# A change to a kernel

A Trainium2 kernel in Tile. Each change is traced through the code before it is run; then its result is given, and at the end why.

## The inputs

From the reference program:

~~~python
kernel_name = 'mk_xattn_ffn_d4_seqx_r8_cc85b9'
~~~

The reference program's inputs, by name, type and shape:

~~~text
x: float32 [32, 64, 128]
ctx_1024: float32 [32, 64, 128]
mask_Bx1xSxS2_ik0: int32 [32, 1, 64, 64]
L0_ffn_w1: float32 [512, 128]
L0_ffn_conv_w: float32 [512, 1, 3]
L0_ffn_conv_b: float32 [512]
L0_ffn_w2: float32 [128, 512]
L1_xattn_Wk: float32 [128, 128]
L1_xattn_Wq: float32 [128, 128]
L1_xattn_Wv: float32 [128, 128]
L1_xattn_Wu: float32 [128, 128]
L1_xattn_bu: float32 [128]
L1_ffn_Wg: float32 [128, 8]
L1_ffn_bg: float32 [8]
L1_ffn_W1: float32 [8, 128, 512]
L1_ffn_b1: float32 [8, 512]
L1_ffn_W2: float32 [8, 512, 128]
L1_ffn_b2: float32 [8, 128]
L2_xattn_Wq: float32 [16, 128, 8]
L2_xattn_Wk: float32 [16, 128, 8]
L2_xattn_Wv: float32 [16, 128, 8]
L2_xattn_Wo: float32 [128, 128]
L2_xattn_bo: float32 [128]
L2_ffn_phi: float32 [128, 64, 32]
L2_ffn_W: float32 [64, 128, 128]
L2_ffn_b: float32 [64, 128]
L3_xattn_Wq: float32 [128, 128]
L3_xattn_bq: float32 [128]
L3_xattn_Wk: float32 [128, 128]
L3_xattn_bk: float32 [128]
L3_xattn_Wv: float32 [128, 128]
L3_xattn_bv: float32 [128]
L3_xattn_Wo: float32 [128, 128]
L3_xattn_bo: float32 [128]
L3_ffn_proj_w: float32 [6, 128]
L3_ffn_anchors: float32 [6, 6]
L3_ffn_routing_temp: float32 []
L3_ffn_w1: float32 [6, 128, 64]
L3_ffn_w2: float32 [6, 64, 128]
~~~

## The kernel

This version passes the check below. Parts that the changes do not touch are left out, as marked.

~~~python
from contextlib import ExitStack
import concourse.bass as bass
import concourse.tile as tile
from concourse import mybir
from concourse._compat import with_exitstack
F32 = mybir.dt.float32
BF16 = mybir.dt.bfloat16
I32 = mybir.dt.int32
U32 = mybir.dt.uint32
AF = mybir.ActivationFunctionType
ALU = mybir.AluOpType
AX = mybir.AxisListType
P = 128
B, S, D = 32, 64, 128
NT = B * S // P
NG = 4
TG = NT // NG
# ... lines 18 to 22 left out
Z_LT, Z_I, Z_J, Z_K, Z_T, Z_P, Z_END = 0, 128, 256, 280, 288, 304, 305
R_BU, R_BO2, R_BO3, R_BG, R_AN, R_RT, R_END = 0, 128, 256, 384, 392, 428, 429
def _bc(ap, axis, n):
    u = ap.unsqueeze(axis)
    shape = list(u.shape)
    shape[axis] = n
    return u.to_broadcast(shape)
@with_exitstack
def tile_layers(ctx: ExitStack, tc: tile.TileContext, io, out):
    nc = tc.nc
    keep = ctx.enter_context(tc.tile_pool(name="keep", bufs=1, reuse_waits="tile"))
    small = ctx.enter_context(tc.tile_pool(name="small", bufs=4, reuse_waits="tile"))
    work = ctx.enter_context(tc.tile_pool(name="work", bufs=2, reuse_waits="tile"))
    dram = ctx.enter_context(tc.tile_pool(name="dram", bufs=1, space=bass.MemoryType.DRAM))
    ps_stack = ctx.enter_context(ExitStack())
    pools = [
        ps_stack.enter_context(tc.tile_pool(name=n, bufs=k, space=bass.MemoryType.PSUM, reuse_waits="tile"))
        for n, k in (("psb", 2), ("psm", 4))
    ]
    def bank(name):
        if len(pools) == 1:
            return banks2(name)[:, :512]
        return pools[1].tile([P, 512], F32, tag="m", name=name)
# ... lines 46 to 67 left out
    rows = keep.tile([P, R_END], F32, name="rows")
    vec = keep.tile([P, V_END], F32, name="vec")
    wat = keep.tile([P, 12, D], F32, name="wat")
    pe_at = [None]
    ident = con[:, C_ID : C_ID + P]
    ones = keep.tile([P, P], F32, name="ones")
# ... lines 74 to 115 left out
    def transposed(tiles, name):
        ps = bank(f"{name}_T")
        for t, a in enumerate(tiles):
            nc.tensor.transpose(ps[:, t * P : (t + 1) * P], a, ident)
        return ps
# ... lines 121 to 123 left out
        ps = transposed([xl[:, t, :] for t in range(TG)], f"{name}{g}")
# ... lines 125 to 127 left out
    def add_to(g, ps):
        nc.vector.tensor_tensor(
            X[g].rearrange("p t d -> p (t d)"), X[g].rearrange("p t d -> p (t d)"), ps, ALU.add
        )
# ... lines 132 to 141 left out
    f0 = f0_stack.enter_context(tc.tile_pool(name="f0p", bufs=1, side="right", reuse_waits="tile"))
# ... lines 143 to 149 left out
    half1 = {}
# ... lines 151 to 158 left out
    def l1_keys(g, cq, pool):
        ps = banks2(f"kv{g}")
# ... lines 161 to 171 left out
        ps = transposed(
            [ks[:, 2 * a : 2 * a + 2].rearrange("p h q u -> p (h q u)") for a in range(4)], f"kv{g}"
        )
        psv = ps.rearrange("p (a k b) -> p a k b", a=4, b=8)
        for h in range(2):
            half = slice(h * 64, h * 64 + 64)
# ... lines 178 to 180 left out
    def l1_scores(p, qs):
        sc = banks2(f"s1_{p}")
        for t2 in range(2):
            for h in range(2):
                for b2 in range(2):
                    half = slice(h * 64, h * 64 + 64)
                    b = 4 * (p % 2) + 2 * t2 + b2
                    pe_at[0] = nc.tensor.matmul(
                        sc[b2 * 64 : b2 * 64 + 64, h * 512 + t2 * 256 : h * 512 + t2 * 256 + 256],
                        qs[half, b, :],
                        kb1[p // 2][half, b].rearrange("p h m -> p (h m)"),
                        start=True,
                        stop=True,
                    )
        return sc.rearrange("p (n m) -> p n m", m=S)
    def l1_less(sc, pool, tag, name):
        mx = small.tile([P, 16], F32, tag="sm_x", name=f"{name}_x")
        nc.vector.tensor_reduce(mx, sc, AX.X, ALU.max)
        e = pool.tile([P, 16, S], F32, tag=tag, name=name)
        nc.vector.tensor_tensor(e, sc, _bc(mx, 2, S), ALU.subtract)
        return e
    def l1_turn(eT, e, h, name):
        ef = e.rearrange("p n m -> p (n m)")
        ps = transposed([ef[:, (4 * h + k) * P : (4 * h + k + 1) * P] for k in range(4)], name)
        nc.scalar.copy(eT[:, h].rearrange("p t a r -> p (t a r)"), ps)
# ... lines 206 to 216 left out
    def second_steps(pool):
        vt, sc_, e_, eT_, po_, o_ = {}, {}, {}, {}, {}, {}
        def load(g):
            vt[g] = pool.tile([P, 8, S], F32, tag="l1_vt", name=f"vt{g}", bufs=3)
            l1_load(vt[g], v_dram[g])
        def scores(p):
            sc_[p] = l1_scores(p, vt[p // 2])
        def largest(p):
            e_[p] = l1_less(sc_.pop(p), pool, "l1_ve", f"ve{p}")
        def expo(p):
            nc.scalar.activation(e_[p], e_[p], AF.Exp, scale=0.25)
        def turn(p):
            eT_[p] = pool.tile([P, 2, 2, 2, P], F32, tag="l1_veT", name=f"veT{p}", bufs=1)
            for h in range(2):
                l1_turn(eT_[p], e_[p], h, f"vt{p}_{h}")
        def values(p):
            ps = bank(f"vo{p}")
            for t2 in range(2):
                l1_values(ps, 2 * p + t2, eT_[p])
            po_[p] = pool.tile([P, 272], F32, tag="l1_vp", name=f"vo{p}")
            nc.scalar.copy(po_[p], ps[:, :272])
        def divide(p):
            g = p // 2
            if p % 2 == 0:
                o_[g] = pool.tile([P, TG, D], F32, tag="l1_vo", name=f"vo{g}", bufs=1)
            po = po_.pop(p).rearrange("p (n k) -> p n k", k=17)
# ... lines 243 to 245 left out
            nc.vector.tensor_tensor(o, po[:, :, :16], _bc(rz, 2, 16), ALU.mult)
        def project(g):
            ps = transposed([o_[g][:, t, :] for t in range(TG)], f"vp{g}")
            oT = work.tile([P, 512], F32, tag="oT", name=f"vp{g}_oT")
# ... lines 250 to 258 stand in the diff
        return lambda *todo: [f(p) for n, *ps in todo for f in steps if f.__name__ == n for p in ps]
    kd = {(ly, g): dram.tile([P, 512], F32, name=f"kd{ly}_{g}") for ly in (2, 3) for g in range(NG)}
    vd = {(ly, g): dram.tile([P, 8 * 8 * 18], F32, name=f"vd{ly}_{g}") for ly in (2, 3) for g in range(NG)}
    def keys16(ly, g, pool, vb):
        at = 1 + 4 * (ly - 1)
        cT = ctxT[:, g * 512 : (g + 1) * 512]
        ps = bank(f"a{ly}k{g}")
        nc.tensor.matmul(ps, wat[:, at, :], cT, start=True, stop=True)
        ks = pool.tile([P, 512], F32, tag=("l1_ks", "l1_vs")[g % 2], name=f"a{ly}kT{g}", bufs=1)
        if ly == 2:
            nc.scalar.copy(ks, ps)
        else:
            nc.scalar.activation(ks, ps, AF.Identity, bias=vec[:, V_BK : V_BK + 1])
        nc.scalar.dma_start(kd[ly, g], ks)
        for q in range(2):
            ps = bank(f"a{ly}v{g}_{q}")
            for b in range(4):
                c = (4 * q + b) * S
                for h in range(2):
                    nc.tensor.matmul(
                        ps[h * 64 : h * 64 + 64, b * D : (b + 1) * D],
                        cT[:, c : c + S],
                        wat[:, at + 1, :],
                        start=True,
                        stop=True,
                    )
            psv = ps.rearrange("p (b a h k) -> p b a h k", b=4, a=8, h=2)
            for h in range(2):
                half = slice(h * 64, h * 64 + 64)
                nc.scalar.copy(vb[half, 4 * q : 4 * q + 4, :, h, :8], psv[half, :, :, h, :])
        nc.scalar.dma_start(vd[ly, g], vb.rearrange("p b a h k -> p (b a h k)"))
# ... lines 290 to 293 left out
    cb3 = f0.tile([3, 512], BF16, name="cb3")
    w2q = f0.tile([P, 512], BF16, name="w2q")
    def mean_abs(name, pool):
# ... lines 297 to 299 left out
        nc.vector.tensor_reduce(s, w, AX.X, ALU.add, apply_absolute_value=True)
        ps = bank(f"{name}_p")
        nc.tensor.matmul(ps[:, :1], ones, s, start=True, stop=True)
        return w, ps
    def quantised(name, w, ps, q):
# ... lines 305 to 308 left out
        step = f0.tile([P, 1], F32, name=f"{name}_st")
        nc.vector.reciprocal(step, sc)
        nc.vector.tensor_scalar(w, w, sc, ROUND, ALU.mult, ALU.add)
        nc.vector.tensor_scalar(w, w, -ROUND, 1.0, ALU.add, ALU.min)
        nc.vector.tensor_scalar(q if q is not None else w, w, -1.0, None, ALU.max)
        return w, step
    def load_conv0():
        nc.sync.dma_start(
            w1k.rearrange("p k f -> p (k f)"), io["conv"][:, : 3 * 512].to_broadcast([P, 3 * 512])
        )
        return lambda w1: nc.gpsimd.tensor_tensor(w1k, w1k, _bc(w1, 1, 3), ALU.mult)
# ... lines 320 to 332 stand in the diff
        rc = small.tile([P, TG], F32, tag="q_r", name=f"{name}_r")
        nc.vector.reciprocal(rc, m)
        s = small.tile([P, TG], F32, tag="q_s", name=f"{name}_s")
        nc.vector.tensor_scalar(s, rc, 127.0, None, ALU.mult)
# ... lines 337 to 353 left out
    def tokens0(g):
        xq, s1, st1 = token_scales(g)
        for t in range(TG):
            nc.scalar.activation(
                xq[:, t, :], xq[:, t, :], AF.Identity, bias=round_c, scale=s1[:, t : t + 1]
            )
            nc.vector.tensor_scalar(
# ... lines 361 to 368 stand in the diff
        nc.scalar.copy(xp[:, 1], psv)
        nc.scalar.copy(xp[:, 2, :, : S - 1], psv[:, :, 1:])
        return xp
    with tc.tile_pool(name="dtw", bufs=1, reuse_waits="tile") as dp:
        db_stack = ExitStack()
        db = db_stack.enter_context(tc.tile_pool(name="dtwb", bufs=2, reuse_waits="tile"))
        vb16 = dp.tile([P, 8, 8, 2, 9], F32, name="vb16")
        at = dp.tile([B, S + 1], F32, name="at")
        nc.gpsimd.memset(at[:, S:], float(S - 1))
        nc.gpsimd.memset(at[:, 0:1], 0.0)
# ... lines 379 to 384 stand in the diff
        rw = dp.tile([P, 16, S], F32, name="rw")
        nc.sync.dma_start(rw.rearrange("p i j -> p (i j)"), io["rw"].to_broadcast([P, 16 * S]))
        nc.sync.dma_start(wat, io["wat"].rearrange("p (w e) -> p w e", e=D))
        nc.sync.dma_start(rows, io["rows"].to_broadcast([P, R_END]))
        nc.sync.dma_start(vec, io["vec"])
        cqs = []
        for k, tag in enumerate(("tb", "tc")):
            cq = dp.tile([P, 2, 4, P], F32, tag=tag, name=f"cq{k}")
# ... lines 393 to 398 left out
        for v in (vb1.rearrange("p b a h k -> p (b a h k)"), vb16.rearrange("p b a h k -> p (b a h k)")):
            n = v.shape[1] // P
            nc.scalar.activation(
                v.rearrange("p (n q) -> p n q", q=P), _bc(ones, 1, n), AF.Copy, scale=0.0
            )
        for h in range(2):
            half = slice(h * 64, h * 64 + 64)
            for v, b, a, k, x in ((vb1, B, 4, 16, 2.0), (vb16, 8, 8, 8, 1.0)):
                nc.scalar.activation(
                    v[half, :, :, h, k:],
                    ones[half, : b * a].rearrange("p (b a k) -> p b a k", a=a, k=1),
                    AF.Copy,
                    scale=x,
                )
# ... lines 413 to 419 stand in the diff
            psv = d2ps[h].rearrange("p (t j) -> p t j", j=S)
            csq = db.tile([P, 512], F32, tag="csq", name=f"csq{g}", bufs=2)
            cT = ctxT[:, g * 512 : (g + 1) * 512]
# ... lines 423 to 425 left out
            xm = db.tile([P, 512], F32, tag="xm", name=f"xm{g}")
            nc.scalar.activation(xm, pt, AF.Copy, scale=-2.0)
            xsq = db.tile([P, 512], F32, tag="xsq", name=f"xsq{g}", bufs=1)
            nc.scalar.activation(xsq, pt, AF.Square)
            for r in range(2):
                nc.tensor.matmul(
                    psv[r * 64 : r * 64 + 64, q * TG : (q + 1) * TG, :],
                    ones[:, :64],
# ... lines 434 to 437 left out
            for b in range(8):
# ... lines 439 to 444 left out
                nc.tensor.matmul(
                    dst, csq[:, b * S : (b + 1) * S], ones[:, :S], start=False, stop=b >= 6
                )
        start = len(nc.cur_bb.bb.instructions)
        for h in range(2):
            ps = d2ps[h]
            d2 = db.tile([P, 512], F32, tag="d2", name=f"d2s{h}", bufs=1)
            nc.vector.tensor_scalar(d2, ps, 0.0, None, ALU.max)
            sq = db.tile([P, 512], F32, tag="sq", name=f"sq{h}")
            nc.scalar.activation(sq, d2, AF.Sqrt)
            gi = db.tile([P, 512], I32, tag="gi", name=f"gi{h}", bufs=1)
            nc.vector.tensor_scalar(gi, d2.bitcast(I32), 1, None, ALU.logical_shift_right)
            nc.vector.tensor_scalar(gi, gi, -1.0, float(0x5F3759DF), ALU.mult, ALU.add)
            er = db.tile([P, 512], F32, tag="er", name=f"er{h}", bufs=1)
            nc.scalar.activation(er, sq, AF.Square)
# ... lines 460 to 467 stand in the diff
                    sq[r * 64 : r * 64 + 64, :].rearrange("p (t j) -> p t j", j=S),
                )
            if h == 0:
                w1, w1_sum = mean_abs("w1T", db)
                w2, w2_sum = mean_abs("w2T", db)
        start_sp = len(nc.cur_bb.bb.instructions)
        for q in range(4):
# ... lines 475 to 482 stand in the diff
        second = second_steps(db)
        for g in range(NG):
            l1_keys(g, cqs[g], dp)
        second(("load", 0))
        l1_padded(0, nc.sync)
        second(("load", 1))
        l1_padded(1, nc.sync)
        for g in range(2, NG):
            nc.gpsimd.memset(kb1[g], 0.0)
            l1_padded(g, nc.gpsimd)
        second(("scores", 0, 1), ("load", 2))
        keys16(2, 0, dp, vb16)
        keys16(2, 1, dp, vb16)
        part = dp.tile([P, 17, S + 1], F32, name="part")
        for i in range(S):
            up = small.tile([B, S], F32, tag="dtw_m", name=f"up{i}")
            nc.vector.tensor_tensor(up, cost[:, i, 1:], cost[:, i, :S], ALU.min)
            nc.vector.tensor_tensor_scan(
                cost[:, i + 1, 1:], up, dist[:, i, :], BIG, ALU.min, ALU.add
            )
            if i == 44:
                second(
                    ("largest", 0, 1), ("scores", 2, 3), ("expo", 0, 1), ("turn", 0), ("values", 0), ("turn", 1),
# ... lines 506 to 511 stand in the diff
        cxp = dp.tile([P, (S + 1) * (S + 1)], F32, tag="cost", name="cxp")
        cx = cxp[:, : NT * D].rearrange("p (t d) -> p t d", d=D)
        pblk = cxp[:, NT * D : 2 * NT * D].rearrange("p (t d) -> p t d", d=D)
        nc.sync.dma_start(
            cx.rearrange("p (g t) d -> p g t d", t=TG),
# ... lines 517 to 526 stand in the diff
        nc.vector.tensor_tensor(stp, cd, cu, ALU.min)
        nc.vector.tensor_tensor(stp, stp, cl, ALU.is_le)
        go = dp.tile([P, 16, S], F32, tag="tb", name="go")
        nc.vector.tensor_tensor(go, cd, cu, ALU.is_le)
        nc.vector.scalar_tensor_tensor(go, go, -0.75, rw, ALU.mult, ALU.add)
# ... lines 532 to 534 left out
        nc.vector.tensor_tensor_scan(stf, gof, gof, 0.0, ALU.max, ALU.max)
        nc.vector.memset(go[:, :, 0:1], 0.0)
        nc.vector.tensor_tensor(go[:, :, 1:], stp[:, :, 1:], stp[:, :, : S - 1], ALU.subtract)
        gob = dp.tile([B, S, S], F32, tag="bij", name="gob")
# ... lines 539 to 549 stand in the diff
            nc.vector.scalar_tensor_tensor(
# ... lines 551 to 562 stand in the diff
                nc.tensor.matmul(
                    ps[r * 64 : r * 64 + 64, k * NT : (k + 1) * NT],
                    at[:, k : k + S],
                    ident[:B, r:B:2],
                    start=True,
                    stop=True,
                )
        lohi = dp.tile([P, 2, NT], F32, name="lohi")
        nc.vector.tensor_copy(lohi, ps[:, : 2 * NT].rearrange("p (k t) -> p k t", k=2))
# ... lines 572 to 600 stand in the diff
        for engine in (mybir.EngineType.PE, mybir.EngineType.Pool, mybir.EngineType.SP):
            in_order(start_sp, engine)
        db_stack.close()
    aw = l1_stack.enter_context(tc.tile_pool(name="a1w", bufs=2, side="right", reuse_waits="tile"))
# ... lines 605 to 609 left out
    def project_steps(g, o, w, name, bias=None):
        oT = work.tile([P, 512], F32, tag="oT", name=f"{name}_oT")
        def turn():
            ps = transposed([o[:, t, :] for t in range(TG)], name)
            if bias is None:
                nc.scalar.copy(oT, ps)
            else:
                nc.scalar.activation(oT, ps, AF.Identity, bias=bias)
        def project():
            ps = bank(f"{name}_o")
            for t in range(TG):
                nc.tensor.matmul(
                    ps[:, t * D : (t + 1) * D], oT[:, t * P : (t + 1) * P], w, start=True, stop=True
                )
            add_to(g, ps)
        return [turn, project]
    def add_row(g, at):
        nc.gpsimd.tensor_tensor(X[g], X[g], _bc(rows[:, at : at + D], 1, TG), ALU.add)
    def l1_query_steps(g):
        v = {}
        def normalise():
            v["xl"] = norm(g, "n2", scalar=True)
            nc.vector.tensor_tensor(X[g], X[g], half1.pop(g), ALU.add)
        def turn_over():
            ps = transposed([v["xl"][:, t, :] for t in range(TG)], f"x1_{g}")
            v["xq"] = aw.tile([P, 4, 16, 8], F32, tag="xq", name=f"xq{g}", bufs=1)
            nc.scalar.copy(v["xq"], ps.rearrange("p (b q k) -> p q k b", q=4, k=16))
        def queries():
            ps = bank(f"q1_{g}")
            for q in range(4):
                nc.tensor.matmul(
                    ps[:, q * P : (q + 1) * P],
                    v["xq"][:, q].rearrange("p k b -> p (k b)"),
                    wat[:, 0, :],
# ... lines 644 to 646 left out
            qs = aw.tile([P, 8, 16, 4], F32, tag="qs", name=f"qs{g}", bufs=1)
            nc.scalar.copy(qs, ps.rearrange("p (q h u) -> p h u q", q=4, h=8))
            nc.sync.dma_start(q_dram[g].rearrange("h p r -> p h r"), qs.rearrange("p h u q -> p h (u q)"))
            qv_[g] = aw.tile([P, 8, S], F32, tag="qv", name=f"qv{g}")
            l1_load(qv_[g], q_dram[g])
        return [normalise, turn_over, queries]
    J0 = 14
# ... lines 654 to 659 stand in the diff
                eT_[p] = aw.tile([P, 2, 2, 2, P], F32, tag="eT1", name=f"t1_{p}_eT")
            l1_turn(eT_[p], e_[p], h, f"t1_{p}_{h}")
        p, odd = divmod(j, 2)
        if odd and 0 <= p < NT // 2:
            nc.scalar.activation(e_[p], e_[p], AF.Exp, scale=0.25)
        if odd and 0 <= p - 2 < NT // 2:
            ps = bank(f"v1_{p - 2}_v")
            for t2 in range(2):
                l1_values(ps, 2 * (p - 2) + t2, eT_[p - 2])
# ... lines 669 to 676 stand in the diff
            outs[g] = aw.tile([P, TG, D], F32, tag="o1", name=f"o1_{g}")
        psv = ps[:, :272].rearrange("p (n k) -> p n k", k=17)
        rz = small.tile([P, 16], F32, tag="sm_r", name=f"d1_{p}_r")
        nc.vector.reciprocal(rz, psv[:, :, 16])
        nc.vector.tensor_tensor(
            outs[g][:, 2 * (p % 2) : 2 * (p % 2) + 2, :].rearrange("p t (h k) -> p (t h) k", k=16),
            psv[:, :, :16],
            _bc(rz, 2, 16),
            ALU.mult,
        )
    for g in range(NG):
        for at, step in zip((9, 11, 12), l1_query_steps(g)):
            later.setdefault(4 * g + at - J0, []).append(step)
        out_steps = {}
        later.setdefault(4 * g + 8, []).insert(
            0, lambda g=g, d=out_steps: d.setdefault(g, project_steps(g, outs[g], wat[:, 3, :], f"u1_{g}"))[0]()
        )
        later.setdefault(4 * g + 9, []).insert(0, lambda g=g, d=out_steps: d.pop(g)[1]())
    with tc.tile_pool(name="f0", bufs=2, reuse_waits="tile") as fw:
        new_xpad(1, fw)
        act_, am2_ = {}, {}
        def hidden0(i):
            g, t = divmod(i, TG)
# ... lines 700 to 702 left out
            xp, act, am2 = group[g], act_[g], am2_[g]
            ps = bank(f"h0_{i}")
# ... lines 705 to 712 left out
            nc.tensor.matmul(ps, onesb[:3, :], cb3, start=False, stop=True)
# ... lines 714 to 722 left out
        def quantised0(i, _):
            g, t = divmod(i, TG)
            act = act_[g]
            s2, _ = scale2[g]
            nc.scalar.activation(
                act[:, t, :], act[:, t, :], AF.Identity, bias=round_c, scale=s2[:, t : t + 1]
# ... lines 729 to 732 left out
        def turn0(i, n2):
# ... lines 734 to 737 left out
            nc.scalar.copy(n2T, ps[:, :512])
            return n2T
        def out0(i, n2T):
            g, t = divmod(i, TG)
            ps = bank(f"o0_{i}")
# ... lines 743 to 750 left out
            nc.vector.scalar_tensor_tensor(
                X[g][:, t, :], ps[:, :D], scale2[g][1][:, t : t + 1], X[g][:, t, :], ALU.mult, ALU.add
            )
        scale2, val, xq0 = {}, {}, {}
        start = len(nc.cur_bb.bb.instructions)
        for i in range(NT + 7):
            if i < NT:
                hidden0(i)
            for lag, step in ((6, out0), (5, turn0), (4, quantised0)):
                if 0 <= i - lag < NT:
                    val[i - lag] = step(i - lag, val.pop(i - lag, None))
            g = i // TG + 1
# ... lines 763 to 769 stand in the diff
    w1e = we.tile([P, 8, 512], F32, name="w1e")
    w2e = we.tile([P, 8, 4, D], F32, name="w2e")
    b2e = we.tile([8, D], F32, name="b2e")
    nc.gpsimd.dma_start(b2e, io["b2"])
# ... lines 774 to 778 left out
    NS, TP = 23, 2 * TG
    sp = we_stack.enter_context(tc.tile_pool(name="srt", bufs=1, reuse_waits="tile"))
    srt = sp.tile([P, Z_END], F32, name="srtc")
    nc.sync.dma_start(srt, io["srt"])
    wg = sp.tile([P, 8], F32, name="wg")
    nc.sync.dma_start(wg, io["Wg"])
# ... lines 785 to 790 stand in the diff
    share = {}
    def top2(lg, n, tril, pool, name):
        gt = pool.tile([P, TG, n, n], F32, tag="tk_g", name=f"{name}_g")
        eq = pool.tile([P, TG, n, n], F32, tag="tk_e", name=f"{name}_e")
        other, own = _bc(lg, 2, n), _bc(lg, 3, n)
        nc.vector.tensor_tensor(gt, other, own, ALU.is_gt)
        nc.vector.tensor_tensor(eq, other, own, ALU.is_equal)
        nc.vector.tensor_tensor(
            eq.rearrange("p t a b -> p t (a b)"),
            eq.rearrange("p t a b -> p t (a b)"),
            _bc(tril, 1, TG),
            ALU.mult,
        )
        nc.vector.tensor_tensor(gt, gt, eq, ALU.add)
        rank = pool.tile([P, TG, n], F32, tag="tk_r", name=f"{name}_r")
        nc.vector.tensor_reduce(rank, gt, AX.X, ALU.add)
# ... lines 807 to 809 left out
        nc.vector.tensor_tensor(w, lg, _bc(m, 2, n), ALU.subtract)
# ... lines 811 to 813 left out
        nc.vector.tensor_reduce(z, w, AX.X, ALU.add)
        rz = small.tile([P, TG], F32, tag="tk_rz", name=f"{name}_rz")
        nc.vector.reciprocal(rz, z)
        nc.vector.tensor_tensor(w, w, _bc(rz, 2, n), ALU.mult)
        return rank, w
    def weights_T(w, n, pool, name, copy=nc.vector.tensor_copy):
        ps = bank(f"{name}_T")
# ... lines 821 to 823 left out
        copy(wT, ps[:n, :])
        return wT
    def gate_steps(g):
        ph, v = phase[g // 2], {}
        at = slice(g % 2 * TG, g % 2 * TG + TG)
# ... lines 829 to 835 stand in the diff
            nc.sync.dma_start(rows_[:, at, :], v["xl"])
        def turn_over():
            v["xT"] = norm_T(g, "n3", v["xl"])[1]
        def gate():
            ps = bank(f"gate{g}")
# ... lines 841 to 844 left out
            lg = sp.tile([P, TG, 8], F32, tag="lg", name=f"lg{g}", bufs=2)
            nc.vector.tensor_tensor(
                lg,
                ps[:, : TG * 8].rearrange("p (t e) -> p t e", e=8),
                _bc(rows[:, R_BG : R_BG + 8], 1, TG),
                ALU.add,
            )
            nc.vector.tensor_scalar(lg, lg, 1.0 / (1.0 + 1e-6), None, ALU.mult)
            rank, w = top2(lg, 8, con[:, C_T8 : C_T8 + 64], sp, f"tk1_{g}")
            oh = ph["oh"][:, at]
            for c in range(2):
                nc.vector.tensor_scalar(oh[:, :, c, :], rank, float(c), None, ALU.is_equal)
            nc.vector.tensor_tensor(ph["a"][:, at], oh[:, :, 0, :], oh[:, :, 1, :], ALU.add)
            wo = sp.tile([P, TG, 2, 8], F32, tag="wo", name=f"wo{g}")
            nc.vector.tensor_tensor(wo, oh, _bc(w, 2, 2), ALU.mult)
            wk = small.tile([P, TG, 2], F32, tag="wk", name=f"wk{g}", bufs=4)
            nc.vector.tensor_reduce(wk, wo, AX.X, ALU.add)
            share[g] = w, wk
        return [normalise, turn_over, gate]
    def sort_steps(h):
        ph = phase[h]
        def places():
# ... lines 867 to 877 stand in the diff
                )
            n_e = ps[:, TP * 8 : end]
            cmp = sp.tile([P, 8, 8], F32, tag="cmp", name=f"cmp{h}")
            nc.vector.tensor_tensor(cmp, _bc(n_e, 2, 8), _bc(srt[:, Z_K : Z_K + 8], 1, 8), ALU.is_gt)
            te = sp.tile([P, 8], F32, tag="te", name=f"te{h}")
            nc.vector.tensor_reduce(te, cmp, AX.X, ALU.add)
            nc.vector.tensor_tensor(
                cmp, _bc(te, 1, 8), con[:, C_T8 : C_T8 + 64].rearrange("p (a b) -> p a b", b=8), ALU.mult
            )
            tb = sp.tile([P, 8], F32, tag="tb", name=f"tb{h}")
            nc.vector.tensor_reduce(tb, cmp, AX.X, ALU.add)
            pos = sp.tile([P, TP, 8], F32, tag="pos", name=f"pos{h}")
            nc.vector.scalar_tensor_tensor(
                pos,
                _bc(tb, 1, TP),
                128.0,
                ps[:, : TP * 8].rearrange("p (t e) -> p t e", e=8),
                ALU.mult,
                ALU.add,
            )
            po = sp.tile([P, TP, 2, 8], F32, tag="po", name=f"po{h}")
            nc.vector.tensor_tensor(po, ph["oh"], _bc(pos, 2, 2), ALU.mult)
            pf = sp.tile([P, TP, 2], F32, tag="pf", name=f"pf{h}")
            nc.vector.tensor_reduce(pf, po, AX.X, ALU.add)
            pu = ph["pos"] = small.tile([P, TP, 2], U32, tag="pu", name=f"pu{h}", bufs=2)
            nc.vector.tensor_copy(pu, pf)
            ti = sp.tile([P, TP * 2], I32, tag="ti", name=f"ti{h}")
# ... lines 905 to 907 left out
            tf = ph["tf"] = sp.tile([P, TP * 2], F32, tag="tf", name=f"tf{h}")
            nc.vector.tensor_copy(tf, ti)
            rf = ph["rf"] = sp.tile([P, TP * 2], F32, tag="rf", name=f"rf{h}")
            nc.vector.scalar_tensor_tensor(
                rf, tf, -128.0, pf.rearrange("p t c -> p (t c)"), ALU.mult, ALU.add
            )
            last = sp.tile([P, 8], F32, tag="last", name=f"last{h}")
            nc.vector.tensor_tensor(last, tb, te, ALU.add)
            ge = sp.tile([1, NS, 8], F32, tag="ge", name=f"ge{h}")
            nc.vector.tensor_tensor(ge, _bc(iota_j[:1], 2, 8), _bc(last[:1], 1, NS), ALU.is_ge)
            ef = sp.tile([1, NS + 1], F32, tag="ef", name=f"ef{h}")
            nc.vector.memset(ef, 0.0)
            nc.vector.tensor_reduce(ef[:, :NS], ge, AX.X, ALU.add)
            nc.vector.tensor_scalar(ef, ef, 7.0, 512.0, ALU.min, ALU.mult)
            ei = ph["ei"] = sp.tile([1, NS + 1], I32, tag="ei", name=f"ei{h}", bufs=2)
            nc.vector.tensor_copy(ei, ef)
            own = sp.tile([8, 2, 8], F32, tag="own", name=f"own{h}")
            nc.vector.tensor_tensor(own[:, 0], tb[:8], ident[:8, :8], ALU.mult)
            nc.vector.tensor_tensor(own[:, 1], last[:8], ident[:8, :8], ALU.mult)
            lim = sp.tile([8, 2], F32, tag="lim", name=f"lim{h}")
            nc.vector.tensor_reduce(lim, own, AX.X, ALU.add)
            te1 = sp.tile([8, 2, NS], F32, tag="te1", name=f"te1_{h}")
            nc.vector.tensor_scalar(te1[:, 0], iota_j[:8], lim[:, 0:1], None, ALU.is_ge)
# ... lines 931 to 933 left out
            ph["te"] = te1
        def slots_of():
            r = ph["r"] = sp.tile([P, TP * 2, P], BF16, tag="r", name=f"r{h}")
            nc.vector.tensor_tensor(
                r, _bc(srt[:, Z_I : Z_I + P], 1, TP * 2), _bc(ph["rf"], 2, P), ALU.is_equal
            )
            cj = sp.tile([P, TP * 2, NS], BF16, tag="cj", name=f"cj{h}")
            nc.vector.tensor_tensor(cj, _bc(iota_j, 1, TP * 2), _bc(ph["tf"], 2, NS), ALU.is_equal)
            c = ph["c"] = sp.tile([P, TP * 2, 2, NS], BF16, tag="c", name=f"c{h}")
            nc.vector.tensor_scalar(c[:, :, 0, :], cj, srt[:, Z_P : Z_P + 1], None, ALU.mult)
            nc.vector.tensor_tensor(
                c[:, :, 1, :], cj, _bc(srt[:, Z_T : Z_T + TP * 2], 2, NS), ALU.mult
# ... lines 946 to 974 left out
    def paced(ins):
        if pe_at[0] is not None:
            tc.add_manual_dep(
                ins.ins,
                pe_at[0].ins.name,
                mybir.DependencyInfo(mybir.DependencyClass.Sync, mybir.DependencyReason.DATA),
                reason="pace",
            )
# ... lines 983 to 1028 left out
        at = (9, 11, 12) if g % 2 == 0 else (9, 11, 12, 14, 15, 16, 17, 18) if g == 1 else (9, 12, 13, 15, 16, 18)
        for k, step in zip(at, steps):
# ... lines 1031 to 1066 left out
    kv16 = {2: kv_buffers(2, kv_stack)}
    with tc.tile_pool(name="f1w", bufs=2, reuse_waits="tile") as fw, tc.tile_pool(name="f1g", bufs=1, reuse_waits="tile") as fg:
# ... lines 1069 to 1097 left out
        def turn_hidden(n):
            h, j, m, t = tile_of(n)
            s = hs.pop(n)
# ... lines 1101 to 1106 left out
        def outputs(n):
            h, j, m, t = tile_of(n)
            if t == 0:
                yo[m] = bank(f"y1_{m}")
            a = hT.pop(n)
# ... lines 1112 to 1119 left out
            if t == TG - 1 or j == NS - 1:
                nt = t + 1
                y = fw.tile([P, TG, D], F32, tag="ys", name=f"ys{m}")
                nc.vector.tensor_copy(
                    y[:, :nt].rearrange("p t d -> p (t d)"), yo.pop(m)[:, : nt * D]
# ... lines 1125 to 1129 left out
        def add_biases1(g):
            wT = weights_T(share[g][0], 8, fw, f"tk1_{g}")
            ps = bank(f"b2_{g}")
# ... lines 1133 to 1136 left out
            add_to(g, ps)
# ... lines 1138 to 1149 left out
            ahead.setdefault(n, []).append(lambda g=g: add_biases1(g))
        q2 = queries16(2, wat[:, 4, :], R_BO2)
        for k, step in enumerate(q2[1]):
            ahead.setdefault(2 * NS - 2 + 2 * k, []).append(lambda step=step: step(0))
# ... lines 1154 to 1160 stand in the diff
            for step in later.pop(LAST + n, []) + ahead.pop(n, []):
                step()
            if n < 2 * NS:
                h, j, m, t = tile_of(n)
# ... lines 1165 to 1173 left out
        for n in sorted(ahead):
            for step in ahead.pop(n):
                step()
# ... lines 1177 to 1182 left out
    nmr = fa.tile([P, NC, NT], F32, name="nmr")
    dm = fa.tile([P, NC, NT], F32, name="dm")
    fac = fa.tile([P, NC, NT], F32, name="fac")
# ... lines 1186 to 1189 left out
    def logits(c, g):
        ps = banks2(f"l{c}_{g}")
# ... lines 1192 to 1200 left out
        at = slice(g * TG, (g + 1) * TG)
# ... lines 1202 to 1208 left out
        nc.scalar.copy(lg.rearrange("p t s -> p (t s)"), ps)
# ... lines 1210 to 1238 left out
    def attention16(ly, q16, wo, bv=None, mask=None, after=None, before={}):
        qTs, (normalise, turn_over, queries) = q16
        kbs, vbs = kv16[ly]
        with tc.tile_pool(name=f"a{ly}", bufs=2, reuse_waits="tile", side="right") as aw:
            os_, es, eTs, later = {}, {}, {}, {}
            po = [None]
            def scores(i):
# ... lines 1246 to 1257 left out
                for h in range(2):
                    for b2 in range(2):
                        half = slice(h * 64, h * 64 + 64)
# ... lines 1261 to 1286 left out
            def values(i):
# ... lines 1288 to 1341 left out
    with tc.tile_pool(name="mask", bufs=1, reuse_waits="tile", side="right") as mp:
# ... lines 1343 to 1348 left out
        attention16(2, q2, wat[:, 7, :], mask=(identb, mb), after=first_logits,
            before={
# ... lines 1351 to 1375 left out
    def turn(c, g):
# ... lines 1377 to 1403 left out
    def slots(s):
        c, g = divmod(s, NG)
        sl = fb.tile([P, 2, TG, CS], F32, tag="sl", name=f"sl{s}", bufs=2)
        ps = [banks2(f"s{s}_{r}") for r in range(2)]
        for k in range(TG):
            for r in range(2):
                half = slice(r * 64, r * 64 + 64)
# ... lines 1411 to 1420 left out
    def experts(s):
        c, g = divmod(s, NG)
        sl, y = sls.pop(s), ybuf[s % 2]
        for h in range(2):
# ... lines 1425 to 1435 left out
            copy = nc.scalar.copy if h == 0 or (s + 1) % NG == 2 else nc.vector.tensor_copy
# ... lines 1437 to 1472 left out
        at = slice(g * TG, (g + 1) * TG)
# ... lines 1474 to 1493 left out
        ps = bank(f"csT{g}")
# ... lines 1495 to 1500 left out
        csT = work.tile([64, 512], F32, tag="oT", name=f"csT{g}")
        nc.scalar.copy(csT, ps[:64, :])
        ps = bank(f"cb{g}")
# ... lines 1504 to 1587 left out
    pools.extend(
        ctx.enter_context(tc.tile_pool(name=f"{n}3", bufs=k, space=bass.MemoryType.PSUM, reuse_waits="tile"))
# ... lines 1590 to 1605 left out
    def experts3(g):
# ... lines 1607 to 1651 left out
        def project():
# ... lines 1653 to 1665 left out
    kv16[3] = kv_buffers(3, ctx)
# ... lines 1667 to 1673 left out
        after=experts3,
    )
def _arrays(i):
# ... lines 1677 to 1703 left out
    for at, name in ((V_BQ, "bq"), (V_BK, "bk"), (V_BV, "bv")):
        vec[:, at] = i[f"L3_xattn_{name}"]
    a["vec"] = vec
    srt = np.zeros((P, Z_END), f)
# ... lines 1708 to 1718 left out
    rows = np.zeros((1, R_END), f)
# ... lines 1720 to 1724 left out
    rows[0, R_RT] = i["L3_ffn_routing_temp"]
    a["rows"] = rows
    wat = [i[f"L1_xattn_W{k}"].T for k in "qkvu"]
# ... lines 1728 to 1759 left out
~~~

## The check

Each version is built for the chip and then run in the instruction-level simulator with its race detector on. The run must end, and the outputs must be finite and agree with the reference within bounds. A version can fail by a data race, a semaphore race, a deadlock, NaN or inf, wrong values, a read of memory that it has not written, or a refusal by the build. The simulator fills memory that was never written with NaN and refuses most reads of bytes that still belong to an earlier tile. Tile gives a tile its slot at its first write; tiles of one tag take their slots in the order in which the code first writes them, while other ready work may be reordered; a deadlock over slots is found when the kernel is built. The race detector takes semaphore waits and drains, with what follows from them, as order. Queue order serves between TensorE's matmuls and transposes, except in the row-tile case below; on another engine it does not order a compute instruction's write after an earlier compute instruction's read, whatever the distance. It also counts as data races, when nothing orders them, two engines on one PSUM bank and 32-partition quadrant, reads included; two matmuls from different row tiles of one tiling mode into one bank and quadrant; and two Pool instructions in which different Q7 cores both read or both write the same 16 partitions, the cores being counted from each operand's start partition. A wait on an engine's compute instruction covers its earlier compute instructions. Most reads of SBUF or PSUM bytes last written under another tensor's name are refused, padding included.

## Change 1, to the kernel above

~~~diff
--- before.py
+++ after.py
@@ -250,9 +250,13 @@
             nc.scalar.copy(oT, ps)
             ps = bank(f"vp{g}_o")
             for t in range(TG):
-                at = ps[:, t * D : (t + 1) * D]
-                nc.tensor.matmul(at, oT[:, t * P : (t + 1) * P], wat[:, 3, :], start=True, stop=False)
-                nc.tensor.matmul(at, ones[:1, :], rows[:1, R_BU : R_BU + D], start=False, stop=True)
+                nc.tensor.matmul(
+                    ps[:, t * D : (t + 1) * D],
+                    oT[:, t * P : (t + 1) * P],
+                    wat[:, 3, :],
+                    start=True,
+                    stop=True,
+                )
             half1[g] = keep.tile([P, TG, D], F32, tag=f"xT{g}", name=f"half1_{g}")
             nc.scalar.copy(half1[g].rearrange("p t d -> p (t d)"), ps)
         steps = (load, scores, largest, expo, turn, values, divide, project)
@@ -320,13 +324,12 @@
     def bias0(pool, parts):
         cb = pool.tile([1, 512], F32, tag="l1_ks", name="cb", bufs=1)
         nc.sync.dma_start(cb, io["conv"][:, 3 * 512 :])
-        def step(k):
+        for k in range(3):
             part = parts.tile([1, 512], BF16, name=f"cb_{k}", bufs=1)
             nc.scalar.copy(part, cb)
-            nc.scalar.dma_start(cb3[k : k + 1, :], part)
+            nc.sync.dma_start(cb3[k : k + 1, :], part)
             if k < 2:
                 nc.gpsimd.tensor_tensor(cb, cb, part, ALU.subtract)
-        return step
     def scales(am, name):
         m = small.tile([P, TG], F32, tag="q_m", name=f"{name}_m")
         nc.vector.tensor_scalar(m, am, EPS_Q, None, ALU.max)
@@ -361,8 +364,7 @@
                 xq[:, t, :], xq[:, t, :], ROUND, st1[:, t : t + 1], ALU.subtract, ALU.mult
             )
         return xq
-    def turn_tokens0(g, xq):
-        ps = transposed([xq[:, t, :] for t in range(TG)], f"n1_{g}")
+    def turn_tokens0(g, ps):
         xp = xpads[g % 2]
         psv = ps.rearrange("p (b s) -> p b s", s=S)
         nc.vector.tensor_copy(xp[:, 0, :, 1:], psv[:, :, : S - 1])
@@ -379,6 +381,7 @@
         cost = dp.tile([P, (S + 1) * (S + 1)], F32, tag="cost", name="cost")[:B].rearrange(
             "b (i j) -> b i j", j=S + 1
         )
+        bias0(dp, db)
         nc.gpsimd.memset(cost[:, 0, :], BIG)
         nc.gpsimd.memset(cost[:, :, 0:1], BIG)
         nc.gpsimd.memset(cost[:, 0, 0:1], 0.0)
@@ -413,7 +416,6 @@
         dist = dp.tile([B, S, S], F32, tag="bij", name="dist")
         d_dram = dram.tile([B, S, S], F32, name="d_dram")
         conv0 = load_conv0()
-        cb_step = bias0(dp, db)
         d2ps = [bank(f"d2_{h}") for h in range(2)]
         for g in range(NG):
             h, q = divmod(g, 2)
@@ -460,8 +462,6 @@
             nc.vector.tensor_tensor(er, er, d2, ALU.subtract)
             nc.vector.tensor_tensor(er, er, gi.bitcast(F32), ALU.mult)
             nc.vector.scalar_tensor_tensor(sq, er, -0.5, sq, ALU.mult, ALU.add)
-            if h == 0:
-                cb_step(0)
             for r in range(2):
                 nc.sync.dma_start(
                     d_dram[16 * h : 16 * h + 16].rearrange("(t r) i j -> r i t j", r=2)[r],
@@ -475,8 +475,6 @@
             nc.sync.dma_start(dist[:, q * 16 : q * 16 + 16], d_dram[:, q * 16 : q * 16 + 16])
         _, step2 = quantised("w2T", w2, w2_sum, w2q)
         w1q, step1 = quantised("w1T", w1, w1_sum, None)
-        cb_step(1)
-        cb_step(2)
         conv0(w1q)
         db_stack.close()
         db = db_stack.enter_context(tc.tile_pool(name="dtwv", bufs=2, reuse_waits="tile"))
@@ -506,6 +504,7 @@
                     ("values", 1),
                 )
                 keys16(2, 2, dp, vb16)
+                keys16(2, 3, dp, vb16)
             if i % 16 == 15:
                 q = i // 16
                 nc.sync.dma_start(part[q * 32 : q * 32 + 32], cost[:, q * 16 : q * 16 + 17, :])
@@ -517,10 +516,10 @@
             io["ctx"].rearrange("(g t p) d -> p g t d", t=TG, p=P),
         )
         second(
-            ("largest", 2, 3), ("divide", 0, 1), ("load", 3), ("scores", 4, 5), ("expo", 2, 3), ("project", 0),
-            ("turn", 2), ("values", 2), ("turn", 3), ("values", 3),
+            ("largest", 2, 3), ("divide", 0, 1), ("load", 3), ("scores", 4, 5), ("expo", 2, 3), ("turn", 2),
+            ("values", 2), ("turn", 3), ("values", 3), ("project", 0),
         )
-        keys16(2, 3, dp, vb16)
+        keys16(3, 0, dp, vb16)
         iota = con[:, C_IO : C_IO + S]
         cd, cu, cl = part[:, :16, :S], part[:, :16, 1:], part[:, 1:, :S]
         stp = dp.tile([P, 16, S], F32, tag="tc", name="stp")
@@ -539,11 +538,9 @@
         for q in range(3, -1, -1):
             nc.sync.dma_start(gob[:, q * 16 : q * 16 + 16, :], go[q * 32 : q * 32 + 32])
         second(
-            ("largest", 4, 5), ("divide", 2, 3), ("scores", 6, 7), ("expo", 4, 5), ("project", 1), ("turn", 4),
-            ("values", 4), ("turn", 5), ("values", 5),
+            ("largest", 4, 5), ("scores", 6, 7), ("expo", 4, 5), ("turn", 4), ("values", 4), ("turn", 5),
+            ("values", 5),
         )
-        nc.scalar.activation(pblk, _bc(ones, 1, NT), AF.Copy, scale=0.0)
-        keys16(3, 0, dp, vb16)
         keys16(3, 1, dp, vb16)
         for i in range(S - 1, 0, -1):
             junk = small.tile([B, S], F32, tag="dtw_m", name=f"jk{i}")
@@ -551,12 +548,16 @@
                 junk, iota[:B], at[:, i + 1 : i + 2], gob[:, i, :], ALU.is_le, ALU.mult,
                 accum_out=at[:, i : i + 1],
             )
-            if i == 20:
-                second(
-                    ("largest", 6, 7), ("divide", 4, 5), ("expo", 6, 7), ("project", 2), ("turn", 6), ("values", 6),
-                    ("turn", 7), ("values", 7),
-                )
+            if i == 58:
+                second(("largest", 6, 7), ("expo", 6, 7), ("turn", 6), ("values", 6), ("turn", 7), ("values", 7))
+            if i == 48:
+                second(("divide", 2, 3), ("project", 1))
+                nc.scalar.activation(pblk, _bc(ones, 1, NT), AF.Copy, scale=0.0)
+            if i == 32:
+                second(("divide", 4, 5), ("project", 2))
                 keys16(3, 2, dp, vb16)
+            if i == 16:
+                second(("divide", 6, 7), ("project", 3))
         ps = bank("ends")
         for k in range(2):
             for r in range(2):
@@ -572,29 +573,31 @@
         pa = dp.tile([P, NT, S], F32, tag="tb", name="pa")
         pb = dp.tile([P, NT, S], F32, tag="tc", name="pb")
         al = {}
-        for g in range(NG + 1):
-            if g < NG:
-                gt = slice(g * TG, (g + 1) * TG)
-                io_b = _bc(iota, 1, TG)
-                nc.vector.tensor_tensor(pa[:, gt], io_b, _bc(lohi[:, 0, gt], 2, S), ALU.is_ge)
-                nc.vector.tensor_tensor(pb[:, gt], io_b, _bc(lohi[:, 1, gt], 2, S), ALU.is_le)
-                for r in range(2):
-                    half = slice(r * 64, r * 64 + 64)
-                    eng = nc.gpsimd if r and g > 1 else nc.vector
-                    eng.tensor_tensor(pblk[half, gt, half], pa[half, gt], pb[half, gt], ALU.mult)
-                al[g] = bank(f"al{g}")
-                for t in range(TG):
-                    k = g * TG + t
-                    nc.tensor.matmul(
-                        al[g][:, t * D : (t + 1) * D], pblk[:, k, :], cx[:, k, :], start=True, stop=True
-                    )
-            if g:
-                add_to(g - 1, al[g - 1])
-            if g == 2:
-                second(("divide", 6, 7), ("project", 3))
-                keys16(3, 3, dp, vb16)
-            if g == 1:
-                group = {0: turn_tokens0(0, tokens0(0))}
+        def path(g):
+            gt = slice(g * TG, (g + 1) * TG)
+            io_b = _bc(iota, 1, TG)
+            nc.vector.tensor_tensor(pa[:, gt], io_b, _bc(lohi[:, 0, gt], 2, S), ALU.is_ge)
+            nc.vector.tensor_tensor(pb[:, gt], io_b, _bc(lohi[:, 1, gt], 2, S), ALU.is_le)
+            for r in range(2):
+                half = slice(r * 64, r * 64 + 64)
+                nc.vector.tensor_tensor(pblk[half, gt, half], pa[half, gt], pb[half, gt], ALU.mult)
+            al[g] = bank(f"al{g}")
+            for t in range(TG):
+                k = g * TG + t
+                nc.tensor.matmul(
+                    al[g][:, t * D : (t + 1) * D], pblk[:, k, :], cx[:, k, :], start=True, stop=True
+                )
+        path(0)
+        path(1)
+        add_to(0, al[0])
+        keys16(3, 3, dp, vb16)
+        xq = tokens0(0)
+        ps = transposed([xq[:, t, :] for t in range(TG)], "n1_0")
+        path(2)
+        group = {0: turn_tokens0(0, ps)}
+        path(3)
+        for g in range(1, NG):
+            add_to(g, al[g])
         nc.vector.tensor_copy(identb, ident)
         in_order(start, mybir.EngineType.DVE)
         in_order(start, mybir.EngineType.Activation)
@@ -654,6 +657,9 @@
     later = {}
     qv_, e_, eT_, outs = {}, {}, {}, {}
     def l1_turn_of(j):
+        p, odd = divmod(j, 2)
+        if not odd and 0 <= p < NT // 2:
+            e_[p] = l1_less(l1_scores(p, qv_[p // 2]), aw, "sm_e1", f"s1_{p}")
         p, h = divmod(j - 2, 2)
         if 0 <= p < NT // 2:
             if h == 0:
@@ -669,8 +675,6 @@
             l1_divide(p - 2, ps)
         for step in later.pop(j, []):
             step()
-        if not odd and 0 <= p < NT // 2:
-            e_[p] = l1_less(l1_scores(p, qv_[p // 2]), aw, "sm_e1", f"s1_{p}")
     def l1_divide(p, ps):
         g = p // 2
         if p % 2 == 0:
@@ -763,7 +767,10 @@
             if i % TG == 0 and g < NG:
                 xq0[g] = tokens0(g)
             if i % TG == 2 and g < NG:
-                group[g] = turn_tokens0(g, xq0.pop(g))
+                xq = xq0.pop(g)
+                group[g] = turn_tokens0(g, transposed([xq[:, t, :] for t in range(TG)], f"n1_{g}"))
+            if i < NG:
+                nc.gpsimd.tensor_tensor(half1[i], half1[i], _bc(rows[:, R_BU : R_BU + D], 1, TG), ALU.add)
             l1_turn_of(i - J0)
     we_stack = ctx.enter_context(ExitStack())
     we = we_stack.enter_context(tc.tile_pool(name="we", bufs=1, reuse_waits="tile"))
@@ -785,6 +792,10 @@
     b1e = sp.tile([8, 512], F32, name="b1e")
     nc.sync.dma_start(b1e, io["b1"])
     iota_j = srt[:, Z_J : Z_J + NS]
+    before = sp.tile([P, P], BF16, name="before")
+    nc.scalar.copy(before, srt[:, Z_LT : Z_LT + P])
+    every = sp.tile([P, P], BF16, name="every")
+    nc.gpsimd.memset(every, 1.0)
     xn_dram = [dram.tile([TP * P, D], F32, name=f"xn_dram{h}") for h in range(2)]
     y_dram = [dram.tile([NS * P, D], F32, name=f"y_dram{h}") for h in range(2)]
     phase = [{} for _ in range(2)]
@@ -829,7 +840,7 @@
         def normalise():
             if g % 2 == 0:
                 ph["oh"] = sp.tile([P, TP, 2, 8], F32, tag="oh", name=f"oh{g}", bufs=2)
-                ph["a"] = sp.tile([P, TP + 1, 8], F32, tag="asg", name=f"asg{g}", bufs=2)
+                ph["a"] = sp.tile([P, TP + 1, 8], BF16, tag="asg", name=f"asg{g}", bufs=2)
                 nc.gpsimd.memset(ph["a"][:, TP], 0.0)
             v["xl"] = norm(g, "n3", scalar=True)
             rows_ = xn_dram[g // 2].rearrange("(t p) d -> p t d", p=P)
@@ -867,11 +878,11 @@
             a = ph["a"].rearrange("p t e -> p (t e)")
             end = (TP + 1) * 8
             ps = bank(f"pre{h}")
-            nc.tensor.matmul(ps[:, :end], srt[:, Z_LT : Z_LT + P], a, start=True, stop=False)
+            nc.tensor.matmul(ps[:, :end], before, a, start=True, stop=False)
             for t in range(TP):
                 nc.tensor.matmul(
                     ps[:, (t + 1) * 8 : end].rearrange("p (t e) -> p t e", e=8),
-                    ones,
+                    every,
                     _bc(ph["a"][:, t], 1, TP - t),
                     start=False,
                     stop=(t == TP - 1),
@@ -1154,7 +1165,7 @@
         for k in range(2):
             for b in range(8):
                 ahead.setdefault(3 + 12 * k + b, []).append(
-                    lambda k=k, b=b: nc.gpsimd.memset(kv16[2][0][k][:, b], 0.0)
+                    lambda k=k, b=b: paced(nc.gpsimd.memset(kv16[2][0][k][:, b], 0.0))
                 )
             ahead.setdefault(11 + 12 * k, []).append(lambda k=k: load_kv(2, k, kv16[2]))
         for n in range(2 * NS + 3):
~~~

### Trace

1. Hunks in order.
   - `project`: one matmul per t into bank `vp{g}_o`; the `R_BU` term is dropped.
   - `bias0`: three steps in one go, with `cb` in tag `l1_ks`, `cb_{k}` in `parts`, and its DMAs on SP. The call moves before the `cost` memsets; the `cb_step` calls go.
   - `turn_tokens0` receives a PSUM bank instead of `xq`.
   - `keys16(2, 3)` moves to i == 44. `keys16(3, 0)` moves earlier and `keys16(3, 3)` moves.
   - `second` lists: project(0) goes last. divide(2,3)/project(1) move to i == 48, divide(4,5)/project(2) to i == 32 and divide(6,7)/project(3) to i == 16. Values 6 and 7 move to i == 58. The `pblk` zeroing moves to i == 48. Tags touched, among others: `l1_vp`, `l1_vo`, `l1_ve`, `l1_veT`, `m`.
   - `path(g)` replaces the al loop; the products are all on VectorE.
   - `l1_turn_of`: the scores come first.
   - f0 loop: Pool adds `R_BU` to `half1[i]` for i < 4.
   - `before`, `every` and `ph["a"]` become BF16.
   - `paced` wraps the kv16 memset.

2. Is the `R_BU` row still added exactly once, before its use? `half1[g]` is written by project(0..3), all traced inside the dtw block. The add runs at i = 0..3 of the f0 loop. The consumer `half1.pop(g)` is in `normalise`, at `4 * g + 9 - J0`, which is i = 9, 13, 17, 21. `rows` is loaded with `to_broadcast([P, R_END])`, so all 128 partitions hold it. Both operands are SBUF, legal for Pool. The sum is the same.

3. Does the early `bias0` read or reuse anything unwritten? `cb` is loaded by SP, then copied and the copy sent for k = 0, 1, 2, and subtracted from for k = 0 and 1. `cb3` is tiled in f0 before the block. Of the three `part` tiles, each is released by its own DMA. `cb`'s slot in `l1_ks` is next taken by `ks` of keys16(2, 0), traced much later. Nothing circular appears.

4. Are the BF16 counts exact? `ph["a"]` holds the sum of two disjoint one-hots, 0 or 1, plus a zero block. `every` is 1.0. `before` is a copy of the `Z_LT` columns, whose contents are left out; by its role it is a 0/1 triangle. Both matmul operands are BF16 and PSUM sums in fp32, so counts stay exact. The start=True matmul covers `[:, :end]` and the later ones add onto it. No fault shows.

5. How do the `l1_vp` slots run now? `po_[p] = pool.tile([P, 272], F32, tag="l1_vp", ...)` gives no bufs. Its pool is `dtwv`, bufs=2. A slot is released when `divide(p)` has read it. The code order of writes is po0, po1 (i == 44), divide 0, 1, po2, po3. After that come po4 and po5 in the third list, now without divide(2,3) before them. Then come po6 and po7 at i == 58, divide 2, 3 at i == 48, divide 4, 5 at i == 32, and divide 6, 7 at i == 16. Eight values copies are traced while only two divides have been.

6. Does the copy into po4 hang? It needs divide(2), on VectorE at i == 48. VectorE must first pass i = 63..49, including largest(6, 7) at i == 58. Those write e6 and e7 in `l1_ve`, whose release is by the transposes of turn(4) and turn(5). ScalarE is stopped at the po4 copy, after the eT4 copies. PE can still do values(4) and turn(5)'s two transposes. With four `m` banks, turn4_0, turn4_1, vo4 and turn5_0 occupy them, and turn5_1 takes turn4_0's bank, already emptied by ScalarE. So e5 is released, and scores(6, 7) come before turn(4). VectorE reaches i == 48. There divide(2) writes o1 in `l1_vo` with bufs=1; o0 was released by project(0), which closed the previous list. po2 is freed and ScalarE continues. The late divide alone does not hang here.

7. Next trip: the copy into po6. It is traced at i == 58 and needs po4 released by divide(4), at i == 32. `divide(4)` has g = 2 and p % 2 == 0, so it makes `o_[2]` with `tag="l1_vo", bufs=1`, and its multiply writes there. The one slot holds o1, written by divide(2, 3) at i == 48. It is released by the reads in project(1): `transposed([o_[g][:, t, :] ...], f"vp{g}")` on PE.

8. Can project(1)'s transposes run before the po6 copy? In code order PE has turn(6), values(6), turn(7), values(7) at i == 58, then project(1) at i == 48, since the loop descends. values(7) reads `eT_[7]`, which `l1_turn` fills by `nc.scalar.copy`. On ScalarE that copy stands after the po6 copy, because the list reads ("values", 6), ("turn", 7). The order on ScalarE is imposed by `in_order(start, mybir.EngineType.Activation)`, and on PE by `in_order(start_sp, mybir.EngineType.PE)`; both starts precede these instructions. The body of `in_order` is left out, but its name and arguments say program order. On PE the tag `m` helps too: `vp1_T`'s bank is first written after `vo7`'s.

9. The cycle is then: ScalarE po6 copy → divide(4) multiply on VectorE (slot po4) → project(1) transposes on PE (slot o1) → values(7) matmuls (PE order, tag `m` order) → eT7 copy → po6 copy (ScalarE order). Could po6 take another slot? The other holds po5, released by divide(5), which is later and writes o2 as well. Nor does an earlier reader of o1 free it, since project(1) is its only reader. In the code before, divide(4, 5) and project(2) sat between largest(6, 7) and values(6), and project(1) before turn(4), so each release preceded the next write.

10. Remaining places. The `pblk` zeroing at i == 48 still precedes `path(0)`, which writes into the same tile. `path` has all products on VectorE with SBUF operands. The banks al0, al1, keys, `n1_0` and al2 rotate through four `m` slots. add_to(1) is traced after path(3): al1, al2 and al3 hold three banks while `n1_0` is emptied by `turn_tokens0` before al3. keys16(3, 3)'s three banks are emptied by ScalarE. That fits. In `l1_turn_of`, e_[p] for j = 2p is now traced before turn(p-1, h=0). `sm_e1` has two slots, and e_[p-2] was turned at j = 2p-2 and 2p-1, so it is free. `paced` adds an edge to an earlier PE instruction only.

11. Weighing: the values, the precision change and the bias move hold. The ring of step 9 does not depend on timing. It rests on bufs=2 for `l1_vp`, bufs=1 for `l1_vo`, and the pinned engine orders. The forecast is that the build finds a slot deadlock before any simulation. The remaining doubt is the unprinted body of `in_order`.

Verdict before the run: it deadlocks (chance of passing: 6 in 100).

### Result

The version deadlocked.

~~~text
DeadlockException: Deadlock detected!
Tile vo2_1503 (needed by I-1506, InstTensorTensor from kernel.py::246) is waiting for a slot of tag 'l1_vo' of pool 'dtwv' (bufs=1); all of that tag's slots are held by vo1_1449.
Tile vo6_1395 (needed by I-1396, InstTensorCopy from kernel.py::237) is waiting for a slot of tag 'l1_vp' of pool 'dtwv' (bufs=2); all of that tag's slots are held by vo4_1281, vo5_1313.
If the tiles on a line above must be live at the same time, raise bufs= for their tag or give some of them another tag.
  line 1767, in kernel: with tile.TileContext(nc) as tc:
~~~

## Trying a fix

Step 9 names this ring. In the message, `vo2_1503` is the output of divide(4), barred by `vo1_1449`, which project(1) releases; `vo6_1395` waits behind `vo4_1281` and `vo5_1313`. Project(1)'s transposes must precede turn(6) and values(6, 7), which moving that work supplies without another buffer.

~~~diff
--- before.py
+++ after.py
@@ -550,7 +550,9 @@
             )
             if i == 58:
-                second(("largest", 6, 7), ("expo", 6, 7), ("turn", 6), ("values", 6), ("turn", 7), ("values", 7))
+                second(("largest", 6, 7), ("expo", 6, 7))
             if i == 48:
-                second(("divide", 2, 3), ("project", 1))
+                second(
+                    ("divide", 2, 3), ("project", 1), ("turn", 6), ("values", 6), ("turn", 7), ("values", 7),
+                )
                 nc.scalar.activation(pblk, _bc(ones, 1, NT), AF.Copy, scale=0.0)
             if i == 32:
~~~

Project(1) reads o1 before the po6 copy can stall ScalarE, so divide(4) gets its `l1_vo` slot and frees po4. Divide(5) frees po5, and project(2) frees o2 before divide(6). No tile or buffer is added, so the space total stays. The `pblk` zeroing waits behind po7 but still precedes `path(0)`. The remaining risk is a later fault that the build had not reached, in the moved keys, the paths or the paced memsets. Chance of passing: 83 in 100.

The patched version passed the check.

The run confirms that the ring is gone and that no later fault fails the check; the patched version was not run on a chip. The patch cures the fault for the check, at the price of tracing turns and values 6 and 7 at i == 48 instead of i == 58. "must precede turn(6) and values(6, 7)" is too strong: standing ahead of `values(7)` on TensorE breaks the ring. `bufs=2` on `l1_vo` is an untested alternative.

## Why change 1 failed

The rule comes from the message and the code: a tile waits for a slot of its tag, so the release of that slot may not stand behind the waiting write. The TensorE and ScalarE links of the ring are read from the code and `in_order`, whose body is left out. In the kernel before the change, `project(1)` stood before `turn(4)`, and `divide(4, 5)` and `project(2)` before `turn(6)`.

On a chip. The build stops while the instructions are being ordered, so no program exists and nothing reaches a chip.

The trace in hindsight. The forecast of a deadlock was right. Steps 7 to 9 decided it, and the message confirms both slot waits.

Step 3's "next taken by `ks` of keys16(2, 0)" rested on left-out lines: the `ks` of `l1_keys` is made there, with an unseen tag, and is traced earlier. Its "each is released by its own DMA" left out the Pool subtraction, which also reads `part` for k = 0 and 1. Step 4 took the contents of `Z_LT` by role, and step 8 took `in_order` by name. The results fit that reading of `in_order`. The patched version keeps the early `bias0`, the BF16 counts, the `half1` add and the late `add_to(1, al[1])`, so the doubts about them, step 10's count of the `m` banks included, close as far as the check goes.

To carry over. When releases are moved later, or the writes that need them earlier, in a software pipeline with pinned engine orders, list for each tag whose slots are reused the next write and the release it needs. Then follow that release through the other tags and engines, to see whether it stands behind the waiting write.
